# A change to a kernel

A Trainium2 kernel in raw Bass. Each change is traced through the code before it is run; then its result is given, and at the end why.

## The inputs

From the reference program:

~~~python
kernel_name = 'mk_prb_d4_jaxref_r8_578ae8'
~~~

The reference program's inputs, by name, type and shape:

~~~text
L0_attn_x: float32 [8, 512, 128]
L0_attn_Wq: float32 [128, 128]
L0_attn_bq: float32 [128]
L0_attn_Wk: float32 [128, 128]
L0_attn_bk: float32 [128]
L0_attn_Wv: float32 [128, 128]
L0_attn_bv: float32 [128]
L0_attn_temperature: float32 [16, 1, 1]
L0_ffn_w_gate: int32 [384, 128]
L0_ffn_w_up: int32 [384, 128]
L0_ffn_w_down: int32 [128, 384]
L1_attn_Wq: float32 [128, 128]
L1_attn_bq: float32 [128]
L1_attn_Wk: float32 [128, 128]
L1_attn_bk: float32 [128]
L1_attn_Wv: float32 [128, 128]
L1_attn_bv: float32 [128]
L1_attn_Wo: float32 [128, 128]
L1_attn_bo: float32 [128]
L1_ffn_r1_w: float32 [64, 134]
L1_ffn_r1_b: float32 [64]
L1_ffn_r2_w: float32 [32, 64]
L1_ffn_w_up: float32 [32, 512, 128]
L1_ffn_w_down: float32 [32, 128, 256]
L1_ffn_a_up: float32 [16, 256, 128]
L1_ffn_a_down: float32 [16, 128, 128]
L2_attn_Wq: float32 [128, 128]
L2_attn_Wk: float32 [128, 128]
L2_attn_Wv: float32 [128, 128]
L2_attn_Wm1: float32 [32, 128]
L2_attn_bm1: float32 [32]
L2_attn_Wm2: float32 [16, 32]
L2_attn_bm2: float32 [16]
L2_attn_Wproj: float32 [128, 128]
L2_attn_Wfc: float32 [512, 128]
L2_attn_Wcp: float32 [128, 512]
L2_ffn_w_g: float32 [8, 128]
L2_ffn_c_fc: float32 [8, 128, 512]
L2_ffn_c_proj: float32 [8, 512, 128]
L3_attn_Wq: float32 [128, 128]
L3_attn_Wk: float32 [128, 128]
L3_attn_Wv: float32 [128, 128]
L3_attn_Wb: float32 [128, 4]
L3_attn_conv_q_w: float32 [128, 4]
L3_attn_conv_k_w: float32 [128, 4]
L3_attn_conv_v_w: float32 [128, 4]
L3_attn_ms_w3: float32 [128, 3]
L3_attn_ms_w15: float32 [128, 15]
L3_attn_ms_w31: float32 [128, 31]
L3_attn_kernel_mix_w: float32 [96, 32]
L3_attn_channel_mixer_w: float32 [128, 128]
L3_attn_fusion_w1: float32 [140, 256]
L3_attn_fusion_b1: float32 [256]
L3_attn_fusion_w2: float32 [256, 12]
L3_attn_fusion_b2: float32 [12]
L3_attn_o_norm_w: float32 [32]
L3_attn_Wo: float32 [128, 128]
L3_ffn_v_first: float32 [4, 256, 128]
L3_ffn_capital_shares: float32 [3]
L3_ffn_ln1_w: float32 [128]
L3_ffn_ln1_b: float32 [128]
L3_ffn_ln2_w: float32 [128]
L3_ffn_ln2_b: float32 [128]
L3_ffn_Wr: float32 [128, 128]
L3_ffn_Wv: float32 [128, 128]
L3_ffn_Wo: float32 [128, 128]
L3_ffn_Ws: float32 [128, 128]
L3_ffn_K_rwkv: float32 [2, 128, 512]
L3_ffn_V_rwkv: float32 [2, 512, 128]
L3_ffn_conf_rwkv: float32 [2, 128]
L3_ffn_W1: float32 [128, 128]
L3_ffn_W2: float32 [128, 128]
L3_ffn_W3: float32 [128, 128]
L3_ffn_conf_trans: float32 [128]
L3_ffn_w_diff: float32 [128]
L3_ffn_W_aff: float32 [128, 3]
L3_ffn_W_bridge: float32 [128, 128]
~~~

## The kernel

This version passes the check below. Parts that the changes do not touch are left out, as marked.

~~~python
import itertools
from contextlib import ExitStack
import numpy as np
import concourse.bass as bass
from concourse import mybir
F32 = mybir.dt.float32
I32 = mybir.dt.int32
U32 = mybir.dt.uint32
BF16 = mybir.dt.bfloat16
F16 = mybir.dt.float16
ALU = mybir.AluOpType
ACT = mybir.ActivationFunctionType
AX = mybir.AxisListType
NB, T, C = 8, 512, 128
R = T // 128
# ... lines 16 to 18 left out
EPS = 1e-5
# ... lines 20 to 22 left out
    def sb(self, name, shape, dt=F32):
        return self.ctx.enter_context(self.nc.sbuf_tensor(name, shape, dt))
    def ps(self, name, shape, dt=F32):
        return self.ctx.enter_context(self.nc.psum_tensor(name, shape, dt))
    def sem(self, name):
        self.sems.append(self.nc.alloc_semaphore(name))
        return self.sems[-1]
# ... lines 30 to 38 left out
def layer_norm(nc, g, tag, src, dst, dst_T, scale=1.0, bias=None, by_row=False, ahead=None, again=False):
# ... lines 40 to 42 left out
        stats = g.stats
        var, std, rstd = (k.sb(f"ln{tag}_{n}", [128, NB * R // 2, 2]) for n in ("var", "std", "rstd"))
        ps = k.ps(f"ln{tag}_ps", [128, 3, T])
        var_ready, std_ready, rstd_ready, xn_ready, last_ready, turned, copied = (g.sem(f"ln{tag}_{n}") for n in (
            "var_ready", "std_ready", "rstd_ready", "xn_ready", "last_ready", "turned", "copied"))
        def normalise(eng, b, r):
            n, s = divmod(b * R + r, 2)
            return eng.tensor_scalar(dst[:, b, r], src[:, b, r], stats[:, n, s, 1:2], rstd[:, n, s:s + 1],
                                     ALU.subtract, ALU.mult)
# ... lines 52 to 54 left out
                def _(sp):
                    ahead(sp)
# ... lines 57 to 76 left out
            def _(pool):
                pool.wait_ge(rstd_ready, 1)
                for b in range(NB):
                    normalise(pool, b, R - 1).then_inc(last_ready, 1)
# ... lines 81 to 155 left out
def attention0(nc, g, w, zeros, empty, beside):
    ctx = ExitStack()
    with ctx:
# ... lines 159 to 188 left out
            var, std, rstd = (k1.sb(f"ln0_{n}", [128, NB * R // 2, 2]) for n in ("var", "std", "rstd"))
# ... lines 190 to 262 left out
                    def normalise(b, rows):
                        for r in range(rows):
                            n, s = divmod(b * R + r, 2)
                            m = v.tensor_scalar(g.XN[:, b, r], g.X[:, b, r], stats[:, n, s, 1:2], rstd[:, n, s:s + 1],
                                                ALU.subtract, ALU.mult)
                        m.then_inc(S["xn_ready"], 1)
# ... lines 269 to 324 left out
                    def taken(b):
                        a.wait_ge(S["turned"], b + 1)
                        a.activation(g.XT[:, b], ps_t[b % 2][:], ACT.Identity).then_inc(S["copied"], 1)
# ... lines 328 to 366 left out
        NE = 16
# ... lines 368 to 371 left out
        S = {n: g.sem(f"a0_{n}") for n in (
            "scores_ready", "max_ready", "exp_ready", "scale_ready", "used", "added",
            "k_made", "k_read", "v_made", "kv_ready", "q_made", "q_read", "parts_ready", "spilled")}
# ... lines 375 to 388 left out
        with nc.Block(no_gpsimd_drain=True) as block:
# ... lines 390 to 465 left out
            def _(a):
                def body(b, s, has_prev):
                    for u in range(NU):
# ... lines 469 to 476 left out
                        for x in range(2):
                            m = a.activation(E[:, u % NE, x], bank(b, u)[:, x], ACT.Exp,
                                             bias=nmax[:, rd % 2, r1, x, q:q + 1], accum_out=Z[:, rd % 2, r1, x, q:q + 1])
# ... lines 480 to 482 left out
            def _(pe):
# ... lines 484 to 496 left out
                def outputs(b, s, rd, part):
                    i, rr = divmod(rd, 2)
                    r1, half = divmod(part, 2)
# ... lines 500 to 569 left out
        S = {n: g.sem(f"f0_{n}") for n in ("weights", "gu", "sig", "h", "out", "added")}
        with nc.Block(no_gpsimd_drain=True) as block:
            @block.sync
            def _(sp):
                ahead(sp)
            @block.gpsimd
            def _(pool):
                for b in range(XSLOTS, NB):
                    pool.wait_ge(S["gu"], (b - XSLOTS + 1) * NH)
                    split_x(pool, g, b, rest[:])
# ... lines 580 to 656 left out
    S = {n: g.sem(f"a1p_{n}") for n in ("projected", "evicted", "v_done", "v_read", "mixed", "rotated", "rested", "cast")}
# ... lines 658 to 725 left out
def attention_rows1(nc, k, w, rows_q, rows_k, v_rows):
    KR = HD * TERMS
    A = {"bo": k.sb("a1_bo", [128, C]), "Wo": k.sb("a1_Wo", [128, 2, C]),
         "Qh": k.sb("a1_Qh", [128, 2, 8, T], BF16), "Kh": k.sb("a1_Kh", [128, 2, 8, T], BF16),
         "Vb": k.sb("a1_V", [128, 2, R, C]),
         "loaded": nc.alloc_semaphore("a1_loaded"), "ones": nc.alloc_semaphore("a1_ones"),
         "v_loaded": [nc.alloc_semaphore(f"a1_v_loaded{s}") for s in range(2)],
         "rows": [[nc.alloc_semaphore(f"a1_rows{s}{hf}") for hf in range(2)] for s in range(2)]}
# ... lines 734 to 760 left out
def attend1(nc, g, A, P, batches, move, ahead, Y, got, weight):
    SCALE = float(1.0 / np.sqrt(HD))
    KR = HD * TERMS
    max_rows, V1, nmax, maxT, max_rest, max_parts, OZ, rZ, rZw, S = (P[n] for n in (
        "max_rows", "V1", "nmax", "maxT", "max_rest", "max_parts", "OZ", "rZ", "rZw", "sems"))
# ... lines 766 to 771 left out
    with ctx:
        k = Core(nc, ctx)
        NE = 8
# ... lines 775 to 805 left out
        def unit(u):
            i, r2 = divmod(u, 8)
            r, q = divmod(r2, 2)
            return i, r, q
        with nc.Block(no_gpsimd_drain=True) as block:
# ... lines 811 to 909 left out
            def _(v):
# ... lines 911 to 919 left out
                def turned(m):
# ... lines 921 to 1009 left out
            def _(pe):
                pe.wait_ge(A["loaded"], 2 * 16)
# ... lines 1012 to 1034 left out
                NP, W = 2, 256
# ... lines 1036 to 1053 left out
                def project(b, rows, out):
                    if rows.start == 0:
                        pe.wait_ge(S["slot_read"], slot_of["spread", 2 * b + 2, 0] + 1)
# ... lines 1057 to 1061 left out
                def turn(m):
# ... lines 1063 to 1075 left out
                def spread(m):
# ... lines 1077 to 1112 left out
                if ends:
# ... lines 1114 to 1117 left out
                    project(NB - 1, slice(0, 4), slot_bank(n)[:, 0]).then_inc(S["slot_made"], 1)
def top_two(v, P, hits, tops, rev, eq, rest, q):
# ... lines 1120 to 1123 left out
    for n in range(2):
# ... lines 1125 to 1134 left out
        if n == 0:
            v.scalar_tensor_tensor(rest, hits[0], -1e30, P, ALU.mult, ALU.add)
# ... lines 1137 to 1156 left out
def turn_rows(nc, g, tag, src, dst, E, beside=None):
    ctx = ExitStack()
    with ctx:
        k = Core(nc, ctx)
        ps = [k.ps(f"{tag}_turned{i}", [E, T]) for i in range(3)]
        turned, read_a, read_v = (g.sem(f"{tag}_{n}") for n in ("turned", "read_a", "read_v"))
        def spread(b):
            return (dst[:, b].rearrange("e (p r) -> e p r", r=R), ps[b % 3][:].rearrange("e (r p) -> e p r", r=R))
        with nc.Block(no_gpsimd_drain=True) as block:
            @block.tensor
            def _(pe):
                for b in range(NB):
                    if b >= 3:
                        pe.wait_ge(read_v if b % 2 == 0 else read_a, (b - 3) // 2 + 1)
                    for r in range(R):
                        m = pe.transpose(ps[b % 3][:, r * 128:(r + 1) * 128], src[:, b, r], g.ident[:])
                    m.then_inc(turned, 1)
            @block.scalar
            def _(a):
                for b in range(0, NB, 2):
                    a.wait_ge(turned, b + 1)
                    out, in_ = spread(b)
                    a.copy(out, in_).then_inc(read_a, 1)
            @block.vector
            def _(v):
                for b in range(1, NB, 2):
                    v.wait_ge(turned, b + 1)
                    out, in_ = spread(b)
                    v.tensor_copy(out, in_).then_inc(read_v, 1)
            if beside:
                @block.gpsimd
                def _(pool):
                    beside(pool)
def route1(nc, g, w, tops, idx_put, idx_get, ahead, A, weights, weights_loaded, rows):
    NE, CAP = 32, int(1.25 * NTOK / 32)
    NS = NE * CAP
    HALF = CAP // 2
    ctx = ExitStack()
    with ctx:
        k = Core(nc, ctx)
        NT = NB * R
        P = k.sb("f1_P", [128, NT, NE])
        hits = [k.sb(f"f1_hit{n}", [128, NT, NE]) for n in range(2)]
        slot = k.sb("f1_slot", [128, 2, NT])
        rev = k.sb("f1_rev", [128, NE])
        q, q2 = k.sb("f1_q", [128, NT]), k.sb("f1_q2", [128, 2, NT])
        xn = g.XN[:].rearrange("p b r c -> p (b r) c")
        def bc(t, shape):
            return t.unsqueeze(2).broadcast_to(shape)
        c1 = ExitStack()
# ... lines 1207 to 1318 stand in the diff
            "product", "evict", "cast", "mix", "rotate", "remain", "add_v", "spill", "landed"))
        EARLY = 9
        c2 = ExitStack()
        with c2:
            k2 = Core(nc, c2)
            eq, rest = k2.sb("f1_eq", SH), k2.sb("f1_rest", SH)
            sum4, sum2 = k2.sb("f1_sum4", [128, NT, 4]), k2.sb("f1_sum2", [128, NT, 2])
            sub, ex = g.sem("f1_sub"), g.sem("f1_ex")
            with nc.Block(no_gpsimd_drain=True) as block:
                @block.vector
                def _(v):
                    v.tensor_reduce(q[:], P[:], AX.X, ALU.max)
                    v.drain()
                    v.tensor_tensor(P[:], P[:], bc(q[:], SH), ALU.subtract).then_inc(sub, 1)
                    v.wait_ge(ex, 1)
                    v.tensor_reduce(sum4[:], P[:].rearrange("p t (n l) -> p t l n", l=4), AX.X, ALU.add)
# ... lines 1335 to 1339 left out
                    v.reciprocal(tops[0][:], q[:])
# ... lines 1341 to 1343 left out
                    v.tensor_tensor(P[:], P[:], bc(tops[0][:], SH), ALU.mult)
                    v.drain()
                    top_two(v, P[:], [h[:] for h in hits], [t[:] for t in tops], rev[:], eq[:], rest[:], q[:])
                    v.tensor_tensor(eq[:], hits[0][:], hits[1][:], ALU.add)
                    v.drain()
                    v.tensor_tensor(P[:], P[:], eq[:], ALU.mult)
                    v.tensor_tensor(slot[:, 0], tops[0][:], tops[1][:], ALU.add)
                    v.drain()
                    v.reciprocal(q[:], slot[:, 0])
# ... lines 1353 to 1356 left out
                def _(a):
                    a.wait_ge(sub, 1)
                    a.activation(P[:], P[:], ACT.Exp).then_inc(ex, 1)
# ... lines 1360 to 1366 left out
                def _(pool):
                    pool.wait_ge(weights_loaded, 4 * 16)
                    mix(pool, 0, 0)
                    mix(pool, 0, 1)
                    rotate(pool, 0)
                @block.tensor
                def _(pe):
                    pe.wait_ge(weights_loaded, 4 * 16)
                    for n in range(EARLY):
                        product(pe, n)
                @block.sync
                def _(sp):
                    A["constants"](sp)
        c3 = ExitStack()
        with c3:
# ... lines 1382 to 1390 left out
            turn_rows(nc, g, "f1_score", P[:].rearrange("p (b r) e -> p b r e", r=R), ST, NE, second_mix)
# ... lines 1392 to 1398 left out
            sums = k3.sb("f1_sums", [128, NB, NE])
# ... lines 1400 to 1411 left out
            S = {n: g.sem(f"f1_{n}") for n in ("spread", "count_ready", "folded", "cand_ready", "cand_turned", "above_ready",
# ... lines 1413 to 1416 left out
            with nc.Block(no_gpsimd_drain=True) as block:
                @block.sync
                def _(sp):
                    for p in range(NQ):
                        sp.dma_start(SQ[32 * p:32 * p + 32], ST[:, 2 * p:2 * p + 2].rearrange("e b t -> e (b t)")
                                     ).then_inc(S["spread"], 16)
                    for t, n in ((fold, "fold"), (less, "L2_less"), (base, "L1_base_row")):
                        sp.dma_start(t[:], w[n]).then_inc(S["spread"], 16)
# ... lines 1425 to 1461 left out
                def _(v):
# ... lines 1463 to 1466 left out
                    v.wait_ge(S["spread"], 7 * 16)
# ... lines 1468 to 1492 left out
                    v.tensor_copy(sum_above[:], sums[:]).then_inc(S["above_ready"], 1)
# ... lines 1494 to 1500 left out
                    v.tensor_copy(sum_equal[:], sums[:]).then_inc(S["equal_ready"], 1)
# ... lines 1502 to 1526 left out
                def _(pe):
                    pe.wait_ge(S["spread"], 7 * 16)
# ... lines 1529 to 1569 left out
def expert_weights1(nc, g, k, w):
    E = {"up": k.sb("f1_up", [C, NL1, 4, 128]), "down": k.sb("f1_down", [128, NL1, 2, C]),
         "aup": k.sb("f1_aup", [C, NL1 // 2, 2, 128]), "adown": k.sb("f1_adown", [128, NL1 // 2, 1, C]),
         "up_loaded": [nc.alloc_semaphore(f"f1e_up_loaded{i}") for i in range(NL1)],
         "down_loaded": [nc.alloc_semaphore(f"f1e_down_loaded{i}") for i in range(NL1)],
         "adapter": [nc.alloc_semaphore(f"f1e_adapter{i}") for i in range(NL1 // 2)],
         "xe": k.sb("f1_xe", [NTOK // 64 * 5 // 4, NL1, 2, C]),
         "rows_loaded": [nc.alloc_semaphore(f"f1e_rows_loaded{i}") for i in range(NL1)]}
# ... lines 1578 to 1591 left out
        rows = g.slots1.rearrange("(e p two) c -> e p two c", p=NTOK // 64 * 5 // 4, two=2)
# ... lines 1593 to 1597 left out
def experts1(nc, g, E, ye, stored):
    NE, CAP = 32, int(1.25 * NTOK / 32)
# ... lines 1600 to 1602 left out
    with ctx:
# ... lines 1604 to 1609 left out
        ps_x = k.ps("f1_ps_x", [C, 2, 512])
# ... lines 1611 to 1613 left out
        S = {n: g.sem(f"f1e_{n}") for n in ("x_turned", "xT_ready", "gu_done", "sg_ready", "h_ready", "y_done", "y_ready")}
        with nc.Block(no_gpsimd_drain=True) as block:
# ... lines 1616 to 1628 left out
            def _(pe):
                def turn(e):
                    pe.wait_ge(rows_loaded[e % NL], (e // NL + 1) * 16)
                    if e >= 2:
                        pe.wait_ge(S["xT_ready"], e - 1)
                    for h in range(2):
                        m = pe.transpose(ps_x[:, e % 2, h * HALF:(h + 1) * HALF], xe[:, e % NL, h], g.ident[0:HALF, 0:HALF])
                    m.then_inc(S["x_turned"], 1)
# ... lines 1637 to 1669 left out
            def _(v):
                def turned(e):
                    v.wait_ge(S["x_turned"], e + 1)
                    v.tensor_copy(xT[:, e % 2], ps_x[:, e % 2, 0:CAP]).then_inc(S["xT_ready"], 1)
                def hidden(e):
# ... lines 1675 to 1683 left out
                    v.tensor_scalar(hd[:, s, 2], hd[:, s, 2], 0.05, None, ALU.mult).then_inc(S["h_ready"], 1)
# ... lines 1685 to 1708 left out
            def _(pool):
                out_rows = g.outs1.rearrange("(e p two) c -> e p two c", p=HALF, two=2)
                for e in range(NE):
                    pool.wait_ge(S["y_ready"], e + 1)
                    pool.dma_start(out_rows[e], ye[:, e % NL]).then_inc(stored[e % NL], 16)
def layer1(nc, g, w):
    ctx = ExitStack()
    with ctx:
# ... lines 1717 to 1731 left out
        P = attention_state1(nc, k)
# ... lines 1733 to 1778 left out
def route2(nc, g, w, tops, idx_put, mix, consts, loaded, scatter_first):
    NE, CAP = 8, int(1.25 * NTOK * 2 / 8)
    NT = NB * R
# ... lines 1782 to 1784 left out
    with ctx:
# ... lines 1786 to 1792 left out
        wg, rev, base, less = consts
# ... lines 1794 to 1799 left out
        ps_h = [k.ps(f"a2_ps_h{i}", [32, T]) for i in range(2)]
        ps_x = [k.ps(f"a2_ps_x{i}", [C, T]) for i in range(4)]
        ps_p = k.ps("f2_ps_p", [128, NB, R, KE])
        S = {n: g.sem(f"f2_{n}") for n in ("scores_done", "scores_read", "scores_turned", "logits_ready",
                                           "hits_ready", "counted", "put_ready", "gap_ready", "exp_ready", "nbm2_ready",
                                           "hid_done", "hid_ready", "made", "taken")}
        with nc.Block(no_gpsimd_drain=True) as block:
            @block.gpsimd
            def _(pool):
                pool.wait_ge(S["put_ready"], 1)
                scatter_first(pool)
            @block.tensor
            def _(pe):
# ... lines 1813 to 1837 left out
                def hidden(b):
                    if b >= 2:
                        pe.wait_ge(S["hid_ready"], b - 1)
                    pe.matmul(ps_h[b % 2][:], mix["Wm1"][:], g.XT[:, b], start=True, stop=True).then_inc(S["hid_done"], 1)
# ... lines 1842 to 1920 left out
            def _(a):
                def hidden(b):
                    a.wait_ge(S["hid_done"], b + 1)
                    a.activation(hid[:, b % 2], ps_h[b % 2][:], ACT.Relu, bias=mix["bm1"][:]).then_inc(S["hid_ready"], 1)
# ... lines 1925 to 1946 left out
def experts_and_scan2(nc, g, w, mix, yT, first, bufs, weights_at, put, ahead, stored):
    NE, CAP = 8, int(1.25 * NTOK * 2 / 8)
# ... lines 1949 to 1953 left out
    NT = len(ORDER)
# ... lines 1955 to 1960 left out
    with ctx:
# ... lines 1962 to 1971 left out
        ps_x, ps_y = k.ps("f2_ps_x", [128, T]), k.ps("f2_ps_y", [128, T])
        ps_h = k.ps("f2_ps_h", [128, NF, TS])
        S = {n: g.sem(f"f2m_{n}") for n in ("x_turned", "xT_ready", "h_done", "r_ready", "h_ready", "y_done", "y_ready",
                                            "gated", "k_spread", "v_spread", "expanded", "k_read", "kv_done", "scanned",
                                            "state_ready", "picked", "sum_read", "q_spread", "row_ready")}
        xl = [g.sem(f"f2m_x_loaded{i}") for i in range(2)]
        in_rows = g.slots2.rearrange("(n p two) c -> n p (two c)", p=128, two=2)
        with nc.Block(no_gpsimd_drain=True) as block:
# ... lines 1980 to 2013 left out
            def _(pe):
                def spread(ps, name, sel, i, turn):
# ... lines 2016 to 2044 left out
                def turn(t):
# ... lines 2046 to 2094 left out
                def copy(i):
                    if i < ALL:
                        a.wait_ge(S["k_spread"], i + 1)
                        if i >= 3:
                            a.wait_ge(S["kv_done"], i - 2)
                        a.copy(gk_e[:, i % 3], ps_k[:]).then_inc(S["k_read"], 1)
# ... lines 2101 to 2104 left out
                def hidden(t):
                    a.wait_ge(S["h_done"], t + 1)
                    if t >= 2:
                        a.wait_ge(S["y_done"], t - 1)
                    rows = hr[:, t % 2]
                    a.activation(rows, ps_h[:], ACT.Relu).then_inc(S["r_ready"], 1)
                    a.drain()
                    a.activation(rows, rows, ACT.Square).then_inc(S["h_ready"], 1)
# ... lines 2113 to 2176 left out
    NT = len(ORDER)
# ... lines 2178 to 2191 left out
        S = {n: g.sem(f"{tag}_{n}") for n in ("k_spread", "v_spread", "expanded", "k_read", "kv_done", "scanned", "state_ready", "picked",
                                           "y_read")}
        with nc.Block(no_gpsimd_drain=True) as block:
            @block.sync
            def _(sp):
                ahead(sp)
# ... lines 2198 to 2247 left out
                def copy(i):
                    a.wait_ge(S["k_spread"], i + 1)
                    if i >= 3:
                        a.wait_ge(S["kv_done"], i - 2)
                    a.copy(gk_e[:, i % 3], ps_k[:]).then_inc(S["k_read"], 1)
# ... lines 2253 to 2288 left out
            def _(pool):
                for i in range(ALL):
                    if i:
                        pool.wait_ge(S["scanned"], i)
                    beside(pool, i)
# ... lines 2294 to 2307 left out
        S = {n: g.sem(f"a2m_{n}") for n in ("y_done", "w_done", "w_ready", "sq_ready", "y_added", "f_done",
                                            "f_read", "h_ready", "m_steps", "m_done", "m_added")}
        with nc.Block(no_gpsimd_drain=True) as block:
            @block.sync
            def _(sp):
                for s in stored:
                    sp.wait_ge(s, 20 * 32)
                rows = g.outs2.rearrange("(n b p r) c -> n b p (r c)", n=2, b=NB, r=R)
                for b in range(NB):
                    for n in range(2):
                        sp.dma_start(Y[:, n, b * R:(b + 1) * R].rearrange("p r c -> p (r c)"), rows[n, b]
                                     ).then_inc(got[b], 16)
# ... lines 2320 to 2362 left out
                def taken(b):
                    a.wait_ge(S["y_done"], b + 1)
                    if b >= 2:
                        a.wait_ge(S["y_added"], b - 1)
                    a.activation(sq[:, b % 2].rearrange("p r c -> p (r c)"), ps_y[b % 2][:], ACT.Square
                                 ).then_inc(S["sq_ready"], 1)
# ... lines 2369 to 2517 left out
            var, std, rstd = (km.sb(f"ln3_{n}", [128, 2, NS, 2]) for n in ("var", "std", "rstd"))
# ... lines 2519 to 2526 left out
            def normalise(eng, which, dst, b, r):
                n, s = divmod(b * R + r, 2)
                return eng.tensor_scalar(dst[:, b, r], g.X[:, b, r], g.stats[:, n, s, 1:2], rstd[:, which, n, s:s + 1],
                                         ALU.subtract, ALU.mult)
            with nc.Block(no_gpsimd_drain=True) as block:
                @block.sync
                def _(sp):
                    load_weights(sp)
# ... lines 2535 to 2545 left out
                    def turn_x(b):
                        pe.wait_ge(S["xn_first"], b + 1)
                        pe.wait_ge(S["xn_rest"], b + 1)
                        if b:
                            pe.wait_ge(S["x_ready"], b)
                        for r in range(R):
                            m = pe.transpose(ps_x[:, r * 128:(r + 1) * 128], g.XN[:, b, r, :], g.ident[:])
                        m.then_inc(S["x_turned"], 1)
# ... lines 2554 to 2608 left out
                def _(pool):
                    pool.wait_ge(S["rstd_ready"], 1)
                    for b in range(NB):
                        normalise(pool, 1, rows, b, R - 1).then_inc(S["last_row"], 1)
                        for r in range(1, R):
                            m = normalise(pool, 0, g.XN, b, r)
                        m.then_inc(S["xn_rest"], 1)
                    pool.wait_ge(S["xn_rest"], NB)
                @block.vector
                def _(v):
                    def rows_out(b):
                        for r in range(R - 1):
                            m = normalise(v, 1, rows, b, r)
                        m.then_inc(S["rows_ready"], 1)
                        normalise(v, 0, g.XN, b, 0).then_inc(S["xn_first"], 1)
# ... lines 2624 to 2663 left out
    NT = NB * R
# ... lines 2665 to 2667 left out
        bidw, cap, rev, W, steps, part, less = weights
# ... lines 2669 to 2674 left out
        sums, posn = k.sb("f3_sums", [128, NB, 2]), k.sb("f3_posn", [128, NT, 2])
# ... lines 2676 to 2682 left out
        S = {n: g.sem(f"f3r_{n}") for n in ("bids_done", "conf_ready", "hits_ready", "counted", "put_ready", "g_done", "g_ready",
                                            "y_done", "y_added")}
        with nc.Block(no_gpsimd_drain=True) as block:
            @block.sync
            def _(sp):
                ahead(sp)
            @block.gpsimd
            def _(pool):
                pool.wait_ge(S["put_ready"], 1)
                for i in range(FIRST_SCATTERS3):
                    scatter(pool, i)
# ... lines 2694 to 2734 left out
            def _(a):
                a.wait_ge(S["bids_done"], NB)
                a.activation(conf[:], ps_b[:, :, 0:4], ACT.Sigmoid).then_inc(S["conf_ready"], 1)
# ... lines 2738 to 2805 left out
                v.tensor_copy(E3["rows"][:], second[:])
# ... lines 2807 to 2826 left out
        scale, bias = g.ln_cols[:, 2:3], g.ln_cols[:, 3:4]
# ... lines 2828 to 2830 left out
        ps_x = [k.ps(f"f3t_ps_x{i}", [C, TILE3]) for i in range(2)]
        ps_h = [k.ps(f"f3t_ps_h{i}", [128, TILE3]) for i in range(3)]
        ps_y = [k.ps(f"f3t_ps_y{i}", [128, R * C]) for i in range(2)]
        S = {n: g.sem(f"f3t_{n}") for n in ("x_turned", "xT_ready", "h_done", "relu_ready", "h_ready", "y_done", "y_ready")}
# ... lines 2835 to 2850 left out
            def _(pool):
                for t in range(3, TILES3):
                    pool.wait_ge(S["y_done"], t - 2)
                    E3["fetch"](pool, t)
            @block.tensor
            def _(pe):
                def turn(t):
                    pe.wait_ge(E3["xl"][t % 2], (t // 2 + 1) * 16)
                    if t >= 2:
                        pe.wait_ge(S["xT_ready"], t - 1)
                    for q in range(R):
                        m = pe.transpose(ps_x[t % 2][:, q * 128:(q + 1) * 128], xe[:, t % 2, q], g.ident[:])
                    m.then_inc(S["x_turned"], 1)
# ... lines 2864 to 2916 left out
            def _(v):
                for t in range(TILES3):
                    for f in range(NF):
                        v.wait_ge(S["relu_ready"], NF * t + f + 1)
                        v.tensor_tensor(hr[:, t % 2, f], hr[:, t % 2, f], hr[:, t % 2, f], ALU.mult).then_inc(S["h_ready"], 1)
# ... lines 2922 to 2926 left out
              "rows": k.sb("f3_weight_rows", [128, TILES3], U32), "weight": k.sb("f3_weight", [128, NB * R]),
# ... lines 2928 to 2996 left out
def chunk_inputs3(nc, g, consts, consts_loaded, VT, G, MK2, spill, mats, scatter):
# ... lines 2998 to 3000 left out
    with ctx:
# ... lines 3002 to 3016 left out
        ps_a, ps_l = k.ps("a3_ps_a", [128, T]), k.ps("a3_ps_l", [128, T])
        S = {n: g.sem(f"a3a_{n}") for n in (
            "mk_done", "mk_read", "we_ready", "proj_done", "beta_done", "beta_ready", "sig_ready", "y_ready", "sq_ready",
            "sums_done", "roots_ready", "rs_ready", "spread_done", "normed", "kb_ready", "hc_ready", "a_done", "l_done",
            "a_masked", "l_masked", "v_done", "v_taps", "v_summed", "v_sig", "v_gated", "vb_ready")}
# ... lines 3022 to 3025 left out
        with nc.Block(no_gpsimd_drain=True) as block:
# ... lines 3027 to 3052 left out
                def rows_out(n):
                    for t in itertools.islice(tiles, n):
                        scatter(pool, t)
# ... lines 3056 to 3195 left out
            def _(v):
# ... lines 3197 to 3217 left out
                def tap(n, s):
                    col = OFF[n] + SIZE[n] - 1 - s
# ... lines 3220 to 3266 left out
def recurrence3(nc, g, w, VT, G, taps, MS, MK2, OT, spill, mats, invs, first_rows, first_weights):
    NC3 = T // 32
    NHB = 2 * NB
    NG = NB * 4 * NC3 // 128
    CH = 32
    ctx = ExitStack()
    with ctx:
# ... lines 3274 to 3279 left out
        both = k.sb("a3_M_BT", [128, NG * CH * CH])
# ... lines 3281 to 3287 left out
        turned = k.sb("a3_turned", [128, NB, 32])
        OTn = OT[:].rearrange("p b (n c) -> p b n c", c=32)
        c1 = ExitStack()
        with c1:
            k1 = Core(nc, c1)
# ... lines 3293 to 3302 left out
            loaded = [g.sem(f"a3c_loaded{i}") for i in range(RING3)]
# ... lines 3304 to 3349 left out
                def _(pool):
                    for n in range(3):
                        pool.wait_ge(S["w_done"], 2 * n + 3)
                        first_weights(pool, n)
# ... lines 3354 to 3475 left out
        S = {n: g.sem(f"a3s_{n}") for n in ("out_read", "conv_done")}
# ... lines 3477 to 3523 left out
def fusion3(nc, g, w, VT, MS, OT, E3, out_rows):
    NH = 4 * R
    ctx = ExitStack()
    with ctx:
        k = Core(nc, ctx)
        W1x, W1f = k.sb("a3f_W1x", [C, 256]), k.sb("a3f_W1f", [64, 256])
        b1 = k.sb("a3f_b1", [128, 2])
# ... lines 3531 to 3546 left out
        ps_h = k.ps("a3f_ps_h", [128, 2, T])
        ps_l = k.ps("a3f_ps_l", [128, NH, 3])
        ps_o, ps_y = k.ps("a3f_ps_o", [C, T]), k.ps("a3f_ps_y", [128, T])
        S = {n: g.sem(f"a3d_{n}") for n in (
            "loaded", "wo_ready", "turned", "br_ready", "F_ready", "F_turned", "FT_ready", "h_done", "h_ready", "l_done",
            "l_read", "diff_ready", "exp_ready", "o_ready", "sq_ready", "ss_ready", "root_ready", "on_ready", "o_turned", "oT_ready",
            "y_done", "y_read", "x_done")}
# ... lines 3554 to 3556 left out
        def by_row(x):
# ... lines 3558 to 3562 left out
        with nc.Block(no_gpsimd_drain=True) as block:
# ... lines 3564 to 3574 left out
            def _(pool):
                for i, s in enumerate(E3["stored"]):
                    pool.wait_ge(s, (TILES3 + 1 - i) // 2 * 16)
                for t in range(NB * R):
                    pool.indirect_dma_start(
                        Y[:, t], None, g.outs1,
                        bass.IndirectOffsetOnAxis(ap=E3["get"][:, t:t + 1], axis=0)).then_inc(got[t // R], 16)
            @block.tensor
            def _(pe):
                def turn(b, n):
                    i = 3 * b + n
                    if i >= 2:
                        pe.wait_ge(S["br_ready"], i - 1)
                    x = (MS[:, b], OT[:, b], VT[:, b, PAD3:PAD3 + T])[n]
                    for r in range(R):
                        m = pe.transpose(ps_t[i % 2][:, r * 128:(r + 1) * 128], by_row(x)[:, r], g.ident[:])
                    m.then_inc(S["turned"], 1)
# ... lines 3592 to 3598 left out
                def hidden(b):
# ... lines 3600 to 3608 left out
                def logits(b):
# ... lines 3610 to 3631 left out
                for i in range(-2, NB + 2):
# ... lines 3633 to 3636 left out
                    if b_hid == 0:
                        pe.wait_ge(S["loaded"], NLD)
# ... lines 3639 to 3653 left out
            def _(a):
                def branch(b, n):
# ... lines 3656 to 3658 left out
                    a.wait_ge(S["turned"], i + 1)
                    a.copy(br[:, b % 3, n], ps_t[i % 2][:]).then_inc(S["br_ready"], 1)
                def features(b):
                    a.wait_ge(S["F_turned"], b + 1)
                    if b:
                        a.wait_ge(S["h_done"], b)
                    a.activation(FT[:].rearrange("f (p r) -> f p r", r=R), in_time(ps_f[:]), ACT.Copy, scale=1.0 / 32
                                 ).then_inc(S["FT_ready"], 1)
                def hidden(b):
                    a.wait_ge(S["h_done"], b + 1)
                    if b:
                        a.wait_ge(S["l_done"], b)
                    for c in range(2):
                        m = a.activation(hid[:, c].rearrange("f (r p) -> f r p", r=R), by_row(ps_h[:, c]), ACT.Gelu,
                                         bias=b1[:, c:c + 1])
                    m.then_inc(S["h_ready"], 1)
# ... lines 3675 to 3682 left out
                def roots(b):
# ... lines 3684 to 3686 left out
                    a.activation(root[:], ss[:], ACT.Sqrt, scale=1.0 / 32).then_inc(S["root_ready"], 1)
                def out_turned(b):
# ... lines 3689 to 3691 left out
                    a.copy(oT[:], ps_o[:]).then_inc(S["oT_ready"], 1)
                for i in range(-2, NB + 2):
# ... lines 3694 to 3707 left out
                    if b_hid == 0:
                        a.wait_ge(S["loaded"], NLD)
# ... lines 3710 to 3714 left out
            def _(v):
                def features(b, n):
# ... lines 3717 to 3734 left out
                def normalise(b):
                    v.wait_ge(S["root_ready"], b + 1)
                    v.reciprocal(root[:], root[:])
                    v.drain()
                    v.tensor_tensor(heads(o[:, b % 3]), heads(o[:, b % 3]), root[:].unsqueeze(2).broadcast_to([128, NH, 32]),
                                    ALU.mult).then_inc(S["on_ready"], 1)
                def sums(b):
# ... lines 3742 to 3773 left out
                for i in range(-2, NB + 3):
                    b_in, b_hid, b_sum, b_norm, b_out, b_add = turns(i)
                    if b_in is not None:
                        features(b_in, 0)
                        features(b_in, 1)
                    if b_sum == 0:
                        v.wait_ge(S["loaded"], NLD)
# ... lines 3781 to 3783 left out
                    if b_norm is not None:
                        normalise(b_norm)
                    if b_add is not None:
                        add_out(b_add)
                    if b_sum is not None:
                        sums(b_sum)
                    if b_in is not None:
                        features(b_in, 2)
                    if b_sum is not None:
                        square_sums(b_sum)
STAGES = ("ln0", "a0", "f0", "ln1", "L1", "ln2", "L2", "L3")
NO_TOKEN = 1.0e6
def build(nc, w, out):
    ctx = ExitStack()
    with ctx:
        g = Core(nc, ctx)
        g.X = g.sb("X", [128, NB, R, C])
        g.XW = g.sb("XW", [128, NB, R, C + 1])
        g.XN = g.XW[:, :, :, 0:C]
        g.XT = g.sb("XT", [C, NB, T])
        g.ident = g.sb("ident", [128, 128])
        g.stats = g.sb("stats", [128, NB * R // 2, 2, 3])
# ... lines 3806 to 3837 left out
                for i in range(2 * b - 4, 2 * b - 2):
                    sp.dma_start(flat[:, i * 10 * (C + 1):(i + 1) * 10 * (C + 1)], empty[:].rearrange("p n c -> p (n c)")
                                 ).then_inc(g.slots_zeroed, 16)
            if b == 6:
                zero_rows(sp, g.slots1, 1280)
        def beside_first_ffn(sp):
            zero_rows(sp, g.outs2, 1024)
            sp.wait_ge(g.slots_zeroed, 16 * 20)
        run = {
# ... lines 3847 to 3853 stand in the diff
            "L3": lambda: layer3(nc, g, w, out.rearrange("b (p r) c -> p b (r c)", r=R)),
        }
        for s in STAGES:
            if s == "ln1":
                until_l1.close()
            if s == "ln2":
                until_l2.close()
            g.recycle_sems()
            run[s]()
def layout(inputs):
# ... lines 3864 to 3884 left out
    turned = [(np.arange(C) - 32 * n) % C for n in range(4)]
    a["L2_W"] = np.stack([a["L2_attn_Wk"].T[:, turned[3]], a["L2_attn_Wv"].T[:, turned[1]], a["L2_attn_Wq"].T], axis=1)
    a["L2_Wm1"] = a["L2_attn_Wm1"].T
    a["L2_bm1"] = a["L2_attn_bm1"].reshape(32, 1)
    a["L2_Wm2"] = np.stack([a["L2_attn_Wm2"].T[:, turned[n] // HD] for n in (3, 3)], axis=1)
    a["L2_bm2"] = np.stack([a["L2_attn_bm2"][turned[n] // HD] for n in (3, 3)], axis=1)
    row = np.arange(128)
# ... lines 3892 to 3900 left out
    a["L1_r1a"] = a["L1_ffn_r1_w"].T[:C]
    a["L1_r1b"] = a["L1_ffn_r1_w"].T[C:]
    a["L1_b1"] = a["L1_ffn_r1_b"].reshape(64, 1)
    a["L1_r2"] = a["L1_ffn_r2_w"].T
    a["rev32"] = np.tile(np.arange(32, 0, -1, dtype=f), (128, 1))
    part = np.arange(128)
    same = part[:, None] % 32 == part[None, :] % 32
# ... lines 3908 to 3965 left out
~~~

## The check

Each version is built for the chip and then run in the instruction-level simulator with its race detector on. The run must end, and the outputs must be finite and agree with the reference within bounds. A version can fail by a data race, a semaphore race, a deadlock, NaN or inf, wrong values, a read of memory that it has not written, or a refusal by the build. The simulator fills memory that was never written with NaN and refuses most reads of bytes that still belong to an earlier tile. The race detector takes semaphore waits and drains, with what follows from them, as order. Queue order serves between TensorE's matmuls and transposes, except in the row-tile case below; on another engine it does not order a compute instruction's write after an earlier compute instruction's read, whatever the distance. It also counts as data races, when nothing orders them, two engines on one PSUM bank and 32-partition quadrant, reads included; two matmuls from different row tiles of one tiling mode into one bank and quadrant; and two Pool instructions in which different Q7 cores both read or both write the same 16 partitions, the cores being counted from each operand's start partition. A wait on an engine's compute instruction covers its earlier compute instructions. Most reads of SBUF or PSUM bytes last written under another tensor's name are refused, padding included.

## Change 1, to the kernel above

~~~diff
--- before.py
+++ after.py
@@ -1207,112 +1207,173 @@
         with c1:
             k1 = Core(nc, c1)
             r1a, r1b = k1.sb("f1_r1a", [C, 64]), k1.sb("f1_r1b", [6, 64])
-            b1, r2 = k1.sb("f1_b1", [64, 1]), k1.sb("f1_r2", [64, NE])
+            b1, r2 = k1.sb("f1_b1", [128, 1]), k1.sb("f1_r2", [128, NE])
+            var, std, rstd, energy = (k1.sb(f"ln1_{n}", [128, NT]) for n in ("var", "std", "rstd", "energy"))
             stats = k1.sb("f1_stats", [128, NT, 6])
-            bst = k1.sb("f1_bst", [128, NT // 2, 2, 3])
             tmp = k1.sb("f1_tmp", [128, NT, C])
             stT = k1.sb("f1_stT", [6, 2, T])
-            hT = k1.sb("f1_hT", [64, 2, T])
-            ps_h = [k1.ps(f"f1_ps_h{i}", [64, T]) for i in range(2)]
+            hT = k1.sb("f1_hT", [128, 2, T])
+            ps_x = [k1.ps(f"ln1_turn{i}", [128, T]) for i in range(2)]
+            ps_h = [k1.ps(f"f1_ps_h{i}", [128, T]) for i in range(2)]
             ps_t = [k1.ps(f"f1_ps_t{i}", [6, T]) for i in range(2)]
-            ps_l = [k1.ps(f"f1_ps_l{i}", [128, R, NE]) for i in range(2)]
-            S = {n: g.sem(f"f1_{n}") for n in ("loaded", "abs_ready", "sums", "roots", "stats_ready", "turned", "stT_ready",
-                                               "h_done", "h_ready", "logits", "logits_read")}
-            NG = 4
-            GT = NT // NG
+            ps_l = k1.ps("f1_ps_l", [128, NT, NE])
+            S = {n: g.sem(f"f1_{n}") for n in ("loaded", "var_ready", "std_ready", "rstd_ready", "energy_ready", "roots",
+                                               "xn_ready", "last_ready", "x_turned", "x_ready", "abs_ready", "stats_ready",
+                                               "turned", "stT_ready", "h_done", "h_ready", "logits")}
+            NP = NB // 2
+            GT = NT // NP
+            mean = g.stats[:, :, :, 1:2].rearrange("p n s o -> p (n s o)")
+            spread = g.stats[:, :, :, 2:3].rearrange("p n s o -> p (n s o)")
+            def normalise(eng, t):
+                return eng.tensor_scalar(xn[:, t], g.X[:, t // R, t % R], mean[:, t:t + 1], rstd[:, t:t + 1],
+                                         ALU.subtract, ALU.mult)
             with nc.Block(no_gpsimd_drain=True) as block:
                 @block.sync
                 def _(sp):
-                    for t, n in ((r1a, "L1_r1a"), (r1b, "L1_r1b"), (b1, "L1_b1"), (r2, "L1_r2"), (rev, "rev32")):
+                    for t, n in ((r1a, "L1_r1a"), (r1b, "L1_r1b"), (rev, "rev32")):
                         sp.dma_start(t[:], w[n]).then_inc(S["loaded"], 16)
+                    for half in range(2):
+                        rows = slice(64 * half, 64 * half + 64)
+                        sp.dma_start(b1[rows], w["L1_b1"]).then_inc(S["loaded"], 16)
+                        sp.dma_start(r2[rows], w["L1_r2"]).then_inc(S["loaded"], 16)
                     ahead(sp)
+                @block.gpsimd
+                def _(pool):
+                    pool.wait_ge(S["rstd_ready"], 1)
+                    for b in range(NB):
+                        normalise(pool, b * R + R - 1).then_inc(S["last_ready"], 1)
+                    pool.wait_ge(S["last_ready"], NB)
                 @block.vector
                 def _(v):
                     def col(n, ts=slice(0, NT)):
                         return stats[:, ts, n:n + 1].rearrange("p t o -> p (t o)")
-                    def moment(n):
-                        return bst[:, :, :, n:n + 1].rearrange("p n s o -> p (n s o)")
-                    for n in range(NT // 2):
-                        v.bn_stats(bst[:, n].rearrange("p s k -> p (s k)"), xn[:, 2 * n:2 * n + 2].rearrange("p s c -> p c s"))
-                    v.drain()
-                    v.tensor_copy(col(0), moment(1))
-                    v.tensor_tensor(q[:], moment(1), moment(1), ALU.mult)
-                    v.tensor_scalar(col(1), moment(2), 1.0 / (C - 1), None, ALU.mult)
-                    v.drain()
-                    v.scalar_tensor_tensor(col(4), q[:], float(C), moment(2), ALU.mult, ALU.add).then_inc(S["sums"], 1)
-                    for i in range(NG):
-                        ts = slice(i * GT, (i + 1) * GT)
+                    def rows_out(j):
+                        for b in (2 * j, 2 * j + 1):
+                            for r in range(R - 1):
+                                m = normalise(v, b * R + r)
+                            m.then_inc(S["xn_ready"], 1)
+                    def features(j):
+                        ts = slice(j * GT, (j + 1) * GT)
                         v.drain()
+                        v.wait_ge(S["last_ready"], 2 * j + 2)
                         v.tensor_reduce(col(2, ts), xn[:, ts], AX.X, ALU.min)
                         v.tensor_reduce(col(3, ts), xn[:, ts], AX.X, ALU.max)
-                        v.wait_ge(S["abs_ready"], i + 1)
+                        v.wait_ge(S["abs_ready"], j + 1)
                         v.tensor_scalar(tmp[:, ts], tmp[:, ts], 1e-6, None, ALU.is_lt)
                         v.drain()
                         v.tensor_reduce(q[:, ts], tmp[:, ts], AX.X, ALU.add)
                         v.drain()
                         v.tensor_scalar(col(5, ts), q[:, ts], 1.0 / C, None, ALU.mult).then_inc(S["stats_ready"], 1)
-                    for b in range(NB):
-                        v.wait_ge(S["logits"], b + 1)
-                        v.tensor_copy(P[:].rearrange("p (b r) e -> p b r e", r=R)[:, b], ps_l[b % 2][:]
-                                      ).then_inc(S["logits_read"], 1)
+                    v.tensor_scalar(var[:], spread, 1.0 / C, EPS, ALU.mult, ALU.add).then_inc(S["var_ready"], 1)
+                    v.memset(col(0), 0.0)
+                    v.wait_ge(S["std_ready"], 1)
+                    v.reciprocal(rstd[:], std[:]).then_inc(S["rstd_ready"], 1)
+                    v.drain()
+                    v.tensor_tensor(energy[:], spread, rstd[:], ALU.mult)
+                    v.drain()
+                    v.tensor_tensor(energy[:], energy[:], rstd[:], ALU.mult).then_inc(S["energy_ready"], 1)
+                    rows_out(0)
+                    rows_out(1)
+                    for j in range(NP):
+                        features(j)
+                        if j + 2 < NP:
+                            rows_out(j + 2)
+                    for j in range(2):
+                        ts = slice(j * NT // 2, (j + 1) * NT // 2)
+                        v.wait_ge(S["logits"], NP // 2 * (j + 1))
+                        v.tensor_copy(P[:, ts], ps_l[:, ts])
                 @block.scalar
                 def _(a):
-                    def features(b):
+                    def taken(b):
+                        a.wait_ge(S["x_turned"], b + 1)
+                        a.copy(g.XT[:, b], ps_x[b % 2][:]).then_inc(S["x_ready"], 1)
+                    def absolutes(j):
+                        a.wait_ge(S["xn_ready"], 2 * j + 2)
+                        a.wait_ge(S["last_ready"], 2 * j + 2)
+                        a.activation(tmp[:, j * GT:(j + 1) * GT], xn[:, j * GT:(j + 1) * GT], ACT.Abs
+                                     ).then_inc(S["abs_ready"], 1)
+                    def stats_turned(b):
                         a.wait_ge(S["turned"], b + 1)
                         if b >= 2:
-                            a.wait_ge(S["h_done"], b - 1)
+                            a.wait_ge(S["h_done"], b // 2)
                         a.copy(stT[:, b % 2], ps_t[b % 2][:]).then_inc(S["stT_ready"], 1)
-                    def hidden(b):
-                        a.wait_ge(S["h_done"], b + 1)
-                        if b >= 2:
-                            a.wait_ge(S["logits"], b - 1)
-                        a.activation(hT[:, b % 2], ps_h[b % 2][:], ACT.Gelu, bias=b1[:]).then_inc(S["h_ready"], 1)
-                    for i in range(NG):
-                        if i == 2:
-                            a.wait_ge(S["sums"], 1)
-                            for n in (1, 4):
-                                c = stats[:, :, n:n + 1].rearrange("p t o -> p (t o)")
-                                a.activation(c, c, ACT.Sqrt).then_inc(S["roots"], 1)
-                        a.activation(tmp[:, i * GT:(i + 1) * GT], xn[:, i * GT:(i + 1) * GT], ACT.Abs
-                                     ).then_inc(S["abs_ready"], 1)
-                    features(0)
-                    for b in range(NB):
-                        if b + 1 < NB:
-                            features(b + 1)
-                        hidden(b)
+                    def hidden(j):
+                        a.wait_ge(S["h_done"], j + 1)
+                        if j >= 2:
+                            a.wait_ge(S["logits"], j - 1)
+                        a.activation(hT[:, j % 2], ps_h[j % 2][:], ACT.Gelu, bias=b1[:]).then_inc(S["h_ready"], 1)
+                    a.wait_ge(S["var_ready"], 1)
+                    a.activation(std[:], var[:], ACT.Sqrt).then_inc(S["std_ready"], 1)
+                    a.wait_ge(S["energy_ready"], 1)
+                    for n, scale in ((1, 1.0 / (C - 1)), (4, 1.0)):
+                        a.activation(stats[:, :, n:n + 1].rearrange("p t o -> p (t o)"), energy[:], ACT.Sqrt, scale=scale
+                                     ).then_inc(S["roots"], 1)
+                    a.wait_ge(S["loaded"], 7 * 16)
+                    for j in range(2):
+                        absolutes(j)
+                        taken(2 * j)
+                        taken(2 * j + 1)
+                    for j in range(NP):
+                        stats_turned(2 * j)
+                        stats_turned(2 * j + 1)
+                        if j + 2 < NP:
+                            absolutes(j + 2)
+                        hidden(j)
+                        if j + 2 < NP:
+                            taken(2 * j + 4)
+                            taken(2 * j + 5)
                 @block.tensor
                 def _(pe):
-                    def turn(b):
+                    def turn_x(b):
+                        pe.wait_ge(S["xn_ready"], b + 1)
+                        if b >= 2:
+                            pe.wait_ge(S["x_ready"], b - 1)
+                        for r in range(R):
+                            if r == R - 1:
+                                pe.wait_ge(S["last_ready"], b + 1)
+                            m = pe.transpose(ps_x[b % 2][:, r * 128:(r + 1) * 128], xn[:, b * R + r], g.ident[:])
+                        m.then_inc(S["x_turned"], 1)
+                    def turn_stats(b):
                         pe.wait_ge(S["stats_ready"], b // 2 + 1)
                         if b >= 2:
                             pe.wait_ge(S["stT_ready"], b - 1)
                         for r in range(R):
                             m = pe.transpose(ps_t[b % 2][:, r * 128:(r + 1) * 128], stats[:, b * R + r], g.ident[:])
                         m.then_inc(S["turned"], 1)
-                    def hidden(b):
-                        if b >= 2:
-                            pe.wait_ge(S["h_ready"], b - 1)
-                        pe.matmul(ps_h[b % 2][:], r1a[:], g.XT[:, b], start=True, stop=False)
-                        pe.wait_ge(S["stT_ready"], b + 1)
-                        pe.matmul(ps_h[b % 2][:], r1b[:], stT[:, b % 2], start=False, stop=True).then_inc(S["h_done"], 1)
-                    def logits(b):
-                        pe.wait_ge(S["h_ready"], b + 1)
-                        if b >= 2:
-                            pe.wait_ge(S["logits_read"], b - 1)
+                    def hidden(j):
+                        if j >= 2:
+                            pe.wait_ge(S["h_ready"], j - 1)
+                        pe.wait_ge(S["x_ready"], 2 * j + 2)
+                        for half in range(2):
+                            pe.matmul(ps_h[j % 2][64 * half:64 * half + 64, :], r1a[:], g.XT[:, 2 * j + half],
+                                      start=True, stop=False)
+                        pe.wait_ge(S["stT_ready"], 2 * j + 2)
+                        for half in range(2):
+                            m = pe.matmul(ps_h[j % 2][64 * half:64 * half + 64, :], r1b[:], stT[:, half],
+                                          start=False, stop=True)
+                        m.then_inc(S["h_done"], 1)
+                    def logits(j):
+                        pe.wait_ge(S["h_ready"], j + 1)
                         for r in range(R):
-                            m = pe.matmul(ps_l[b % 2][:, r], hT[:, b % 2, r * 128:(r + 1) * 128], r2[:],
-                                          start=True, stop=True)
+                            for half in range(2):
+                                rows = slice(64 * half, 64 * half + 64)
+                                m = pe.matmul(ps_l[:, (2 * j + half) * R + r], hT[rows, j % 2, r * 128:(r + 1) * 128], r2[rows],
+                                              start=True, stop=True)
                         m.then_inc(S["logits"], 1)
-                    pe.wait_ge(S["loaded"], 5 * 16)
+                    for b in range(4):
+                        turn_x(b)
+                    pe.wait_ge(S["loaded"], 7 * 16)
                     pe.wait_ge(S["roots"], 2)
-                    turn(0)
-                    for b in range(NB):
-                        if b + 1 < NB:
-                            turn(b + 1)
-                        hidden(b)
-                        if b:
-                            logits(b - 1)
-                    logits(NB - 1)
+                    for j in range(NP):
+                        turn_stats(2 * j)
+                        turn_stats(2 * j + 1)
+                        hidden(j)
+                        if j + 2 < NP:
+                            turn_x(2 * j + 4)
+                            turn_x(2 * j + 5)
+                        if j:
+                            logits(j - 1)
+                    logits(NP - 1)
         SH = [128, NT, NE]
         J = projection1(nc, g, k, weights, weights_loaded, rows)
         product, evict, cast, mix, rotate, remain, add_v, spill, landed = (J[n] for n in (
@@ -3847,7 +3908,7 @@
             "ln0": lambda: None,
             "a0": lambda: attention0(nc, g, w, zeros, empty, beside_first_attention),
             "f0": lambda: ffn0(nc, g, w, beside_first_ffn),
-            "ln1": lambda: layer_norm(nc, g, "1", g.X, g.XN, g.XT, by_row=True),
+            "ln1": lambda: None,
             "L1": lambda: layer1(nc, g, w),
             "ln2": lambda: None,
             "L2": lambda: layer2(nc, g, w),
~~~

### Trace

1. The hunks in order.
- Allocations in `c1`: `b1` and `r2` grow to 128 partitions. `var`, `std`, `rstd` and `energy` are new and `bst` goes. `hT` and `ps_h` grow to 128 partitions. `ps_x` is new with two tiles. `ps_l` becomes one `[128, NT, NE]` tensor. Semaphores are added and dropped, with `NP = 4` and `GT = 8`.
- Sync: seven loads on `loaded`, with `b1` and `r2` each loaded once per partition half.
- GpSimd: a new block normalises row `R - 1` of each batch and increments `last_ready`.
- Vector: computes `var`, `rstd`, `energy`, `rows_out` and `features`, zeroes `col(0)`, and makes two final copies out of `ps_l`. The semaphore `logits_read` is gone.
- Scalar: new Sqrt work, `taken`, `absolutes`, `stats_turned`, and `hidden` per pair of batches.
- Tensor: `turn_x`, `turn_stats`, `hidden` writing two 64-partition halves, and `logits` reading two 64-partition halves.
- Stage table: `ln1` becomes a no-op.

2. PSUM space. Each `[*, T]` fp32 tile holds 512 × 4 = 2048 bytes per partition, which is one bank. `ps_x` takes 2, `ps_h` 2 and `ps_t` 2. `ps_l` holds 32 × 32 × 4 = 4096 bytes, which is 2 banks. The total is 8 of 8, so it fits if nothing outside `c1` holds PSUM. The printed `k` allocations in `route1` are SBUF only. The allocations of `layer1` are left out. SBUF growth is four tiles of 128 bytes, less `bst`.

3. Count on `loaded`. Three DMAs plus 2 × 2 make 7, and both waiting engines use `7 * 16`. Does `rows = slice(...)` in the sync function clobber the `rows` parameter passed later to `projection1`? It is assigned inside the nested function, so it is local there, and the same holds in `logits`. The parameter survives.

4. Who writes `g.stats` now that `ln1` is gone? The printed `layer_norm` reads `stats = g.stats`, with mean at index 1, and `spread` takes index 2 as the old `moment(2)` did. The writer is in lines left out, so no finding rests on it. `col(0)` set to zero and `energy = spread * rstd * rstd` match the mean and squared sum of normalised rows. Column 1 is `sqrt(energy / 127)` and column 4 is `sqrt(energy)`.

5. Chain on Vector and Scalar. `var_ready` leads to the Sqrt, `std_ready` to the reciprocal, and `rstd_ready` releases Pool. The `v.drain()` after the reciprocal orders Vector's own reads of `rstd`. The second `energy` product follows a drain. The `memset` of `col(0)` comes before `stats_ready`, which `turn_stats` waits on, and a wait on an engine's compute instruction covers its earlier compute instructions. Columns 1 and 4 are covered by `pe.wait_ge(S["roots"], 2)`.

6. `xn` writers and readers. `features(j)` drains, then waits for `last_ready >= 2j + 2`. `absolutes(j)` waits for both `xn_ready` and `last_ready` at `2j + 2`. `turn_x(b)` waits `xn_ready >= b + 1`, and `last_ready >= b + 1` before r = 3. Pool's operands all start at partition 0, so each core keeps its own 16 partitions. Each semaphore has one incrementing engine.

7. Progress. Vector: `rows_out(0)` and `rows_out(1)` give `xn_ready = 4`. Tensor `turn_x(2)` needs `x_ready >= 1`, which `taken(0)` gives after `absolutes(0)`. At j = 0, `features(0)` gives `stats_ready = 1`, and `rows_out(2)` gives `xn_ready = 6`. `turn_stats(0)` and `turn_stats(1)` run, Scalar copies both, `absolutes(2)` passes, and `hidden(0)` on Tensor needs `x_ready >= 2` and `stT_ready >= 2`, both met. `turn_x(4)` needs `x_ready >= 3`, met by the opening loop, which leaves it at 4. `turn_x(5)` needs 4. At j = 1, `turn_x(6)` needs 5, from `taken(4)` after Scalar's `hidden(0)`. At j = 2, Scalar's `hidden(2)` needs `logits >= 1`, issued in Tensor's trip 1. At j = 3 it needs 2, issued in trip 2. No cycle forms.

8. Slot reuse. `stT[:, b % 2]` for b = 2 and 3 waits `h_done >= 1`, which is incremented on the last matmul that reads both slots. `ps_t[0]` at b = 2 waits `stT_ready >= 1`. `ps_h[0]` at j = 2 waits `h_ready >= 1`. `hT[:, 0]` at j = 2 waits `logits >= 1`. Every slot has its wait.

9. `hidden` on Tensor writes partitions 0 to 63 and 64 to 127 of one bank, each with `start=True`. Does the second start clear the first group's bits? The Trainium skill, page "PSUM — Partial Sum Buffer", states that the zero region is the bank times the quadrants written. Quadrants 0 and 1 are independent of 2 and 3. Both operands start at partition 0, so these are column tiles of one row tile, and the accumulation stands.

10. `logits(j)`. For half 0 the operands `hT[0:64]` and `r2[0:64]` start at partition 0. For half 1 they start at partition 64. The Trainium skill, page "TensorE: Matmul & The Clock Gate", states that the row position follows the operands' start partition, so these are two row tiles of the same 64-row mode. The output index is `(2j + half) * 4 + r`, at 128 bytes each, with 16 indices per bank. For j = 0, r = 0 the indices are 0 and 4, at bytes 0 and 512, both in the first bank of `ps_l`. For j = 1 they are 8 to 15, still the first bank. For j = 2 and 3 they are 16 to 31, the second bank. Each output spans all 128 partitions, so all four quadrants are shared.

11. Is anything placed between the half 0 and half 1 matmuls? The inner loop `for half in range(2)` issues them back to back. The only wait is `h_ready` before the loop, and the only increment is on the last matmul. Queue order does not serve across row tiles under the check. The PSUM page of the Trainium skill also says different row tiles cannot use one bank at once and that software must separate them. The old code used `hT[64, ...]` from partition 0 only, a single row tile. This is a conflict in bank and quadrant at `logits(0)`, r = 0, on every schedule.

12. Remaining places. The first copy reads indices 0 to 15 after `logits >= 2`, while `logits(2)` writes the other bank. The second copy waits for 4. The final copies into `P` carry no increment, and the next block's Vector reduce reads `P`. The old last copy had an increment that nothing printed waited on, so the order rests on the block boundary, whose handling is not printed. It comes later than step 11 in any case.

13. Weighing. Build limits appear met, the waits form no cycle, and the slots close. The unordered pair of row-tile matmuls into one `ps_l` bank is certain and is reached in Tensor's trip j = 1. An unwritten `g.stats` would come earlier, but no printed line shows it. The forecast is a PSUM conflict reported as a data race.

Verdict before the run: it fails with a data race (chance of passing: 6 in 100).

### Result

The version failed with a data race.

~~~text
PsumBankConflict: PSUM bank conflict (core 0): PE WRITE(f1_ps_l) and the earlier PE WRITE(f1_ps_l) both use PSUM bank 6, partitions 0-31, and nothing orders them: the earlier instruction is PE instruction #1943 and engine PE is only synchronized with PE instructions through #1930. PSUM collision: two Tensor Engine matmuls from different row tiles (stationary operands at SBUF partitions 0 and 64, tiling mode 64x128) write the same PSUM bank quadrant (partitions 0-127 and 0-127) without ordering. The PE array runs different row tiles of one tiling mode concurrently; on trn2 this is NRT error 1004 (PSUM_COLLISION) at 4 or more fp32 columns per matmul and silently wrong sums at 1-2 columns.
Prior Instruction I-5113 :  PE Matmult wait:S[f1_h_ready]>=1 out=[dt.float32@f1_ps_l_set:[[1024, 128], [1, 32]]] in=[dt.float32@f1_r2_set:[[32, 64], [1, 32]], dt.float32@f1_hT_set:[[1024, 64], [1, 128]]] start_tensor_calc=True stop_tensor_calc=True tile_size=(64, 128) tile_position=(0, 0) 
Current Instruction I-5114 :  PE Matmult out=[dt.float32@f1_ps_l_set+128:[[1024, 128], [1, 32]]] in=[dt.float32@f1_r2_set+2048:[[32, 64], [1, 32]], dt.float32@f1_hT_set+65536:[[1024, 64], [1, 128]]] start_tensor_calc=True stop_tensor_calc=True tile_size=(64, 128) tile_position=(64, 0) 
~~~

## Trying a fix

Step 11 found it: I-5113 and I-5114 are the r = 0 pair of `logits(0)`, at row positions 0 and 64, in bank 6. A repair must give each row tile its own bank of `ps_l`; the final copies must then wait for all products and restore batch order.

~~~diff
--- before.py
+++ after.py
@@ -1281,6 +1281,7 @@
                     for j in range(2):
                         ts = slice(j * NT // 2, (j + 1) * NT // 2)
-                        v.wait_ge(S["logits"], NP // 2 * (j + 1))
-                        v.tensor_copy(P[:, ts], ps_l[:, ts])
+                        v.wait_ge(S["logits"], NP)
+                        v.tensor_copy(P[:].rearrange("p (i h r) e -> p h i r e", h=2, r=R)[:, j],
+                                      ps_l[:, ts].rearrange("p (i r) e -> p i r e", r=R))
                 @block.scalar
                 def _(a):
@@ -1358,5 +1359,5 @@
                             for half in range(2):
                                 rows = slice(64 * half, 64 * half + 64)
-                                m = pe.matmul(ps_l[:, (2 * j + half) * R + r], hT[rows, j % 2, r * 128:(r + 1) * 128], r2[rows],
+                                m = pe.matmul(ps_l[:, (half * NP + j) * R + r], hT[rows, j % 2, r * 128:(r + 1) * 128], r2[rows],
                                               start=True, stop=True)
                         m.then_inc(S["logits"], 1)
~~~

Half 0 now fills indices 0 to 15 and half 1 indices 16 to 31, one 2 KiB bank each, so no bank sees two row tiles. `ps_l` keeps its size. Both copies wait for `logits >= 4`, and each strided view puts index `(half * NP + j) * R + r` back at batch `2j + half`. The main risk is a later fault that the first one hid, such as something in left-out lines that relied on the removed `ln1` stage. Chance of passing: 82 in 100.

The patched version passed the check.

The pass confirms that one bank of `ps_l` per row tile, with the copies held until `logits` reaches 4, removes the conflict in the simulator; the patched version was not run on a chip. It cures the fault. The try was too strict in saying that a repair must give each row tile its own bank: a semaphore wait that orders the matmuls of the two row tiles would also serve. The patch gives up the overlap of the first copy with the last two `logits` calls, and neither hunk was tested alone. The feared fault behind the removed `ln1` stage did not appear.

## Why change 1 failed

The rule that decides is in the message and on the PSUM page cited in step 11: different row tiles of one tiling mode may not write one bank and quadrant at once, and software must keep them apart. Before the change, `hT` filled 64 partitions from 0, so all `logits` products were of one row tile and queue order sufficed. A chip would be harmed: that page reports error 1004 at 4 or more fp32 columns, and these matmuls write 32.

The trace in hindsight. Steps 10 and 11 decided it and hold: they place the pair in two row tiles and one bank. Step 2 rested on left-out PSUM allocations, step 4 on the unseen writer of `g.stats`, and step 12 on the unprinted block boundary. The patched version also uses 8 banks in `c1`, skips `ln1`, zeroes `col(0)` and ends with `P` copies that carry no increment, so its pass closes those doubts in the simulator. The trace named no second fault, and none showed.

To carry over. When a change makes matmul operands start at different partitions, as stacking two batches on partition halves does here, work out the row tile of each matmul and the PSUM bank and quadrants of its output. Matmuls from different row tiles of one tiling mode must not write one bank and quadrant unless a semaphore wait or a drain orders them, since TensorE queue order does not separate them.
